# Two transformer layers of attention and expert blocks with sandwich norms

A Trainium2 kernel in Tile, and a series of changes to it. Each change is traced through the code, then its result is given.

The kernel runs four blocks over 1024 tokens, eight tiles of 128: `attention0`, `experts0`, `attention1` and `experts1`, with the residual in `self.x` and block outputs in `self.acc`. Mean terms that the later norms do not see are left out of the residual and added back by `shifted`, which computes `shift` on gpsimd and adds it to `self.x` on the scalar engine. In `experts1`, `crowded` compares the largest count of the first 14 experts with a threshold and loads the result into a register that selects between two paths. `to_slots` fetches 336 gathered rows per expert and scatters the products into two DRAM `sums`; `to_all` runs every token through every expert with its weight. Semaphores and slot waits are derived from tile accesses, and a tile keeps its slot from its first write until all its accessors are done.

## The inputs

The reference program's inputs, by name, type and shape:

~~~text
L0_attn_X: float32 [1, 1024, 256]
L0_attn_ln_w: float32 [256]
L0_attn_ln_b: float32 [256]
L0_attn_W_in: float32 [256, 768]
L0_attn_W_out: float32 [256, 256]
L0_ffn_Wg: float32 [8, 256, 256]
L0_ffn_Wu: float32 [8, 256, 256]
L0_ffn_Wd: float32 [8, 256, 256]
L0_ffn_Ga: float32 [2, 256, 64]
L0_ffn_Gb: float32 [2, 64, 256]
L0_ffn_Ua: float32 [2, 256, 64]
L0_ffn_Ub: float32 [2, 64, 256]
L0_ffn_Da: float32 [2, 256, 64]
L0_ffn_Db: float32 [2, 64, 256]
L0_ffn_Wr: float32 [256, 8]
L0_ffn_temperature: float32 [1]
L1_attn_Wq: float32 [256, 2048]
L1_attn_Wk: float32 [256, 2048]
L1_attn_Wv: float32 [256, 2048]
L1_attn_Wb: float32 [256, 16]
L1_attn_bb: float32 [16]
L1_attn_Wg: float32 [256, 2048]
L1_attn_Wo: float32 [2048, 256]
L1_attn_qconv_w: float32 [2048, 4]
L1_attn_qconv_b: float32 [2048]
L1_attn_kconv_w: float32 [2048, 4]
L1_attn_kconv_b: float32 [2048]
L1_attn_qn_w: float32 [128]
L1_attn_qn_b: float32 [128]
L1_attn_kn_w: float32 [128]
L1_attn_kn_b: float32 [128]
L1_ffn_gate_weight: float32 [16, 256]
L1_ffn_gate_up_weights: float32 [16, 352, 256]
L1_ffn_down_weights: float32 [16, 256, 176]
L1_ffn_shared_gate_up: float32 [704, 256]
L1_ffn_shared_down: float32 [256, 352]
~~~

## The kernel

This version passes the check below. Parts that the changes do not touch are left out, as marked.

~~~python
import math
from contextlib import ExitStack
import concourse.bass as bass
import concourse.tile as tile
from concourse import mybir
from concourse.masks import make_identity
from concourse._compat import with_exitstack
F32, I32, U32 = mybir.dt.float32, mybir.dt.int32, mybir.dt.uint32
AF = mybir.ActivationFunctionType
ALU = mybir.AluOpType
AX = mybir.AxisListType
PSUM = bass.MemoryType.PSUM
P = 128
T = 1024
TT = T // P
HALF = 512
D = 256
KC = D // P
EPS = 1e-5
H = 16
DH = 16
SLOT = 32
ROT = DH // 2
DK = 128
HG = 2
E0, F0, R0, NL = 8, 256, 64, 2
E1, F1, TOP1 = 16, 176, 4
FS = 2 * F1
SP1 = 14
CP, CT = 112, 3
CAP = CP * CT
SLOTS = SP1 * T
SPARE = 16 * T
FD = FS + (E1 - SP1) * F1
FG1 = 4
UNITS = ((0, 2), (2, 2), (4, 4))
L1F = [(lo, min(FG1 * P, FD - lo)) for lo in range(0, FD, FG1 * P)]
FT = F1 - P
UP = 64
GW = 2 * P + UP + FT
SW = KC * GW + 2 * D
S3 = 3
XW, XID, XR = D, D + SP1, D + 16
G_CENTER = 1.0 / math.e
G_LOWER = 0.5 - math.log(4.0 / 3.0)
G_UPPER = 0.5
C_LNW, C_LNB, C_QCW, C_KCW, C_QCB, C_KCB, C_QNW, C_QNB, C_KNW, C_KNB, C_ALL = (
    0, 2, 4, 68, 132, 148, 164, 165, 166, 167, 168,
)
class Net:
    def __init__(self, ctx, tc, a, out):
        self.tc, self.nc, self.a, self.out = tc, tc.nc, a, out
        nc = self.nc
        self.const = ctx.enter_context(tc.tile_pool(name="const", bufs=1))
        self.keep = ctx.enter_context(tc.tile_pool(name="keep", bufs=1))
        self.wpool = ctx.enter_context(tc.tile_pool(name="wts", bufs=2))
        self.small = ctx.enter_context(tc.tile_pool(name="small", bufs=4))
        self.row = ctx.enter_context(tc.tile_pool(name="row", bufs=3))
        self.dram = ctx.enter_context(tc.tile_pool(name="dram", bufs=1, space=bass.MemoryType.DRAM))
        self.x = self.keep.tile([P, TT, D], F32, name="x")
        self.acc = self.keep.tile([P, TT, D], F32, name="acc")
        self.hT = self.keep.tile([P, KC, T], F32, name="hT")
        xin = a["x"].rearrange("(t p) d -> p t d", p=P)
        def load_x(i):
            nc.sync.dma_start(out=self.x[:, 2 * i : 2 * i + 2, :], in_=xin[:, 2 * i : 2 * i + 2, :])
        self.load_x = load_x
        self.cp = self.const.tile([P, C_ALL], F32, name="cp")
# ... lines 68 to 70 left out
        self.ident = self.const.tile([P, P], F32, name="ident")
        make_identity(nc, self.ident)
        self.nhalf = self.const.tile([P, TT], F32, name="nhalf")
        nc.gpsimd.memset(self.nhalf, -0.5)
        self.mv0 = self.const.tile([P, TT, 2], F32, name="mv0")
        self.mvs = self.const.tile([P, 3, TT, 2], F32, name="mvs")
        self.rss = self.const.tile([P, 3, TT], F32, name="rss")
        self.norms = [0] * (TT // 2)
        self.rs0 = self.const.tile([P, TT], F32, name="rs0")
# ... lines 80 to 84 left out
        with tc.tile_pool(name="late", reuse_waits="tile", bufs=1) as late:
            self.w_out = late.tile([P, KC, D], F32, name="w_out")
            self.oT = late.tile([P, H * SLOT // P, T], F32, name="oT")
            with tc.tile_pool(name="awts", reuse_waits="tile", bufs=1) as aw:
                self.w_in = aw.tile([P, KC, 3 * D], F32, name="w_in")
                self.rope = aw.tile([P, TT, 3, ROT], F32, name="rope")
                nc.sync.dma_start(out=self.w_in, in_=a["w_in"].rearrange("(k p) f -> p k f", p=P))
                nc.sync.dma_start(out=self.rope, in_=a["rope"].rearrange("(t p) j c -> p t j c", p=P))
                self.low = aw.tile([NL * R0, 6, D], F32, name="low")
                self.attention0()
            self.experts0()
        with tc.tile_pool(name="route", reuse_waits="tile", bufs=1) as self.route:
# ... lines 97 to 112 left out
    def load_next(self, after=None):
# ... lines 114 to 117 left out
        w = self.wpool.tile([P, 3 * FG1 * D], F32, tag="w", name=f"w_{kind}_{g}")
        def put(at, n, *shape):
            v = w[:, at : at + n]
            if len(shape) == 2:
                return v.rearrange("p (a b) -> p a b", a=shape[0])
            return v.rearrange("p (a b c) -> p a b c", a=shape[0], b=shape[1])
# ... lines 124 to 162 left out
    def scales(self, srcs):
        nc = self.nc
        n = len(srcs)
        mv = self.small.tile([P, n, 2], F32, tag="mv", name="mv")
        for i, src in enumerate(srcs):
            st = self.small.tile([P, 6], F32, tag="st", name="st")
            nc.vector.bn_stats(st, src)
            nc.vector.bn_aggr(mv[:, i, :], st)
        ve, rs, nb = (self.small.tile([P, n], F32, tag=t, name=t) for t in ("ve", "rs", "nb"))
# ... lines 172 to 175 left out
    def pair(self, v, tp):
        return [v[:, 2 * tp + i, :] for i in range(2)]
    def pinned(self, ins):
        return self.tc.keep_in_program_order(ins)
    def turning(self, ps, tp, acc=None):
        nc, pinned = self.nc, self.pinned
        xs, accs = self.pair(self.x, tp), self.pair(self.acc, tp)
        def small(tag, *shape):
            return self.small.tile([P, 2, *shape], F32, tag=tag, name=tag)
        def stats(mv, i, src):
            st = self.small.tile([P, 6], F32, tag="st", name="st")
            pinned(nc.vector.bn_stats(st, src))
            pinned(nc.vector.bn_aggr(mv[:, i, :], st))
        def scale(mv, rs):
            ve = small("ve")
            pinned(nc.vector.tensor_scalar(ve, mv[:, :, 1], EPS, None, ALU.add))
            nc.gpsimd.tensor_tensor(rs, ve, self.nhalf[:, 0:2], ALU.pow)
        n = self.norms[tp]
# ... lines 194 to 202 left out
        yield
        mv2, rs2 = small("mv", 2), small("rs")
        for i, x in enumerate(xs):
            pinned(nc.vector.scalar_tensor_tensor(x, accs[i], rs[:, i : i + 1], x, ALU.mult, ALU.add))
            yield
            stats(mv2, i, x)
            yield
        scale(mv2, rs2)
        yield
        nb = small("nb")
        pinned(nc.vector.scalar_tensor_tensor(nb, mv2[:, :, 0], -1.0, rs2, ALU.mult, ALU.mult))
        yield
        if n == 2:
            h = self.hrow[:, 2 * tp : 2 * tp + 2, 0:D]
        else:
            h = self.row.tile([P, 2, D], F32, tag="h2", name="h")
        for i, x in enumerate(xs):
            nc.scalar.activation(
                h[:, i, :], x, AF.Identity, scale=rs2[:, i : i + 1], bias=nb[:, i : i + 1]
            )
        ps = (yield) or ps
        self.turn(ps, h, tp)
        yield
    SCALED, NORMED, PIECES = 5, 10, 12
    def turn(self, ps, h, tp):
        nc = self.nc
        pt = ps.tile([P, KC, 2, P], F32, tag="b1", name="pt")
# ... lines 230 to 236 left out
        def take(t, n):
            for _ in range(n):
                next(t)
# ... lines 240 to 248 left out
        take(t, self.PIECES - self.SCALED)
        for t in (first, t):
            self.todo.extend([None, None, lambda ps, t=t: t.send(ps)])
    def shifted(self):
        nc = self.nc
        lost = self.route.tile([P, 3, TT], F32, name="lost")
        shift = self.route.tile([P, TT], F32, name="shift")
        nc.gpsimd.tensor_tensor(lost, self.mvs[:, :, :, 0], self.rss, ALU.mult)
        nc.gpsimd.tensor_tensor(shift, lost[:, 0, :], lost[:, 1, :], ALU.add)
        nc.gpsimd.tensor_tensor(shift, shift, lost[:, 2, :], ALU.add)
        nc.gpsimd.tensor_scalar(shift, shift, -1.0, None, ALU.mult)
        def add(tt):
            x = self.x[:, tt, :]
            nc.scalar.activation(x, x, AF.Identity, bias=shift[:, tt : tt + 1])
        return add
    def catch_up(self, ps, n):
        while self.todo and n > 0:
            step = self.todo.pop(0)
            if step is not None:
                step(ps)
            n -= 1
    def turn_out(self, ps, tts):
        nc = self.nc
        rs, nb = self.scales([self.acc[:, tt, :] for tt in tts])
        outv = self.out.rearrange("(t p) d -> p t d", p=P)
        for i, tt in enumerate(tts):
            x, acc = self.x[:, tt, :], self.acc[:, tt, :]
            nc.scalar.activation(
                acc, acc, AF.Identity, scale=rs[:, i : i + 1], bias=nb[:, i : i + 1]
            )
            nc.vector.tensor_tensor(x, x, acc, ALU.add)
            nc.sync.dma_start(out=outv[:, tt, :], in_=x)
    def merged(self, ps):
        nc = self.nc
        views = self.loaded[0]
        for e in range(NL):
            r = slice(e * R0, (e + 1) * R0)
            for i in range(3):
                pl = ps.tile([P, KC, D], F32, tag="b1", name="pl")
# ... lines 288 to 295 left out
    def normed0(self, tts):
# ... lines 297 to 299 left out
        for i, tt in enumerate(tts):
            st = self.small.tile([P, 6], F32, tag="st", name="st")
            nc.vector.bn_stats(st, self.x[:, tt, :])
            nc.vector.bn_aggr(mv[:, i, :], st)
        ve, rsx = (self.small.tile([P, n], F32, tag=t, name=t) for t in ("ve0", "rsx0"))
# ... lines 305 to 307 left out
        for i, tt in enumerate(tts):
            xn = self.row0.tile([P, D], F32, tag="h", bufs=6, name="xn")
# ... lines 310 to 314 left out
    def normed_by_channel(self, tt, xn, ps):
        nc = self.nc
        pt = ps.tile([P, KC, P], F32, tag="b1", name="pt")
        for k in range(KC):
            nc.tensor.transpose(pt[:, k, :], xn[:, k * P : (k + 1) * P], self.ident)
        for k in range(KC):
            nc.scalar.activation(
                self.hT[:, k, tt * P : (tt + 1) * P], pt[:, k, :], AF.Identity,
                scale=self.cp[:, C_LNW + k : C_LNW + k + 1],
                bias=self.cp[:, C_LNB + k : C_LNB + k + 1],
            )
    def project0(self, tt, ps, qk, va, rotate):
        nc = self.nc
        pq = ps.tile([P, 2 * D], F32, tag="b1", name="pq")
        pv = ps.tile([P, D], F32, tag="b1", name="pv")
# ... lines 330 to 337 left out
        ra = self.row0.tile([P, 2 * H, ROT], F32, tag="ra", bufs=2, name="ra")
        rb = self.row0.tile([P, 2 * H, ROT], F32, tag="rb", bufs=2, name="rb")
# ... lines 340 to 344 left out
        if rotate is not nc.vector:
            turn = self.row0.tile([P, 2 * H, ROT], F32, tag="rc", bufs=2, name="rc")
# ... lines 347 to 353 left out
    def attention0(self):
        nc, tc = self.nc, self.tc
        G = P // SLOT
        NG = H // G
        QT = TT // 2
        with ExitStack() as ctx:
            self.row0 = ctx.enter_context(tc.tile_pool(name="a_row", reuse_waits="tile", bufs=2))
            big = ctx.enter_context(tc.tile_pool(name="a_big", reuse_waits="tile", bufs=1))
            qkp = ctx.enter_context(tc.tile_pool(name="a_qk", reuse_waits="tile", bufs=2))
            pp = ctx.enter_context(tc.tile_pool(name="a_p", reuse_waits="tile", bufs=6))
            ps = ctx.enter_context(tc.tile_pool(name="a_ps", reuse_waits="tile", bufs=7, space=PSUM))
            pso = ctx.enter_context(tc.tile_pool(name="a_pso", reuse_waits="tile", bufs=1, space=PSUM))
            qk = big.tile([P, TT, 2, H, SLOT], F32, name="qk")
            va = big.tile([P, TT, H, SLOT], F32, name="va")
            oT = self.oT
            kT = big.tile([P, NG, T], F32, name="kT")
# ... lines 370 to 374 left out
            def turned(dst, g, j, hf):
                pt = ps.tile([P, QT, P], F32, tag="b1", name="pt")
# ... lines 377 to 380 left out
            def rows(j):
                return slice(j * SLOT, (j + 1) * SLOT)
            def half(hf):
                return slice(hf * HALF, (hf + 1) * HALF)
# ... lines 385 to 387 left out
            def unsigned(n):
                qh, g = steps[n]
                raws[n] = qkp.tile([P, HALF], F32, tag="qT", bufs=2, name=f"qT_{qh}_{g}")
                turned(raws[n], g, 0, qh)
            def signed(n):
                qh, g = steps[n]
                ready[qh, g] = qkp.tile([P, HALF], F32, tag="qTm", name=f"qTm_{qh}_{g}")
                turned(ready[qh, g], g, 0, qh)
            def largest(first):
# ... lines 397 to 399 left out
                for n, (qh, g) in enumerate(steps):
                    raw = raws.pop(n)
                    pm = self.small.tile([P, QT, G, 2], F32, tag="pm", bufs=2, name="pm")
                    for s, (kh, tt, pair) in enumerate(order):
                        if n == 0 and s == len(order) // 2:
                            turned(kT[:, 0, half(1)], 0, 1, 1)
                        scs = [ps.tile([P, HALF], F32, tag="b1", name="sc") for _ in range(2)]
# ... lines 407 to 447 left out
            def attend(qh, g, alone):
                qm = ready.pop((qh, g))
                po = []
                def summed(st, pe):
                    def do(c):
                        if st == 0:
                            po.append(pso.tile([P, HALF], F32, tag="po", name="po"))
# ... lines 455 to 471 left out
                for st in range(TT):
                    pe = {}
                    pairs = list(reversed(range(G // 2)))
                    if alone():
                        scs = []
                        for pair in pairs:
                            pe[pair] = pp.tile([P, 2, HALF], F32, tag="pe", name="pe")
                            for i in range(2):
                                scs.append((pair, i, ps.tile([P, HALF], F32, tag="b1", name="sc")))
# ... lines 481 to 488 left out
                    for pair in pairs:
                        pe[pair] = pp.tile([P, 2, HALF], F32, tag="pe", name="pe")
                        for i in range(2):
                            sc = ps.tile([P, HALF], F32, tag="b1", name="sc")
# ... lines 493 to 501 left out
            def finished_slowly():
                for _ in range(6):
                    yield
                for tp in range(QT // 2):
                    cx = self.row.tile([P, 2, H, DH], F32, tag="h2", name="cx")
# ... lines 507 to 514 left out
                    def acc(i):
                        po = ps.tile([P, D], F32, tag="b1", name="po")
                        projected(2 * tp + i, cT[:, :, i, :], po)
# ... lines 518 to 520 left out
            def by_token(tt, dst, ps):
                pt = ps.tile([P, H, SLOT], F32, tag="b1", name="pt")
# ... lines 523 to 527 left out
                rec = self.small.tile([P, H, 1], F32, tag="rec", name="rec")
                self.pinned(nc.vector.reciprocal(rec, pt[:, :, DH : DH + 1]))
                self.pinned(
                    nc.vector.tensor_tensor(dst, pt[:, :, 0:DH], rec.to_broadcast([P, H, DH]), ALU.mult)
                )
            def by_channel(cx, ps):
                cx = cx.rearrange("p i h c -> p i (h c)")
                pc = ps.tile([P, KC, 2, P], F32, tag="b1", name="pc")
# ... lines 536 to 538 left out
                cT = self.row.tile([P, KC, 2, P], F32, tag="cT", bufs=2, name="cT")
                nc.scalar.copy(cT, pc)
                return cT
            def projected(tt, cT, po):
                for k in range(KC):
                    nc.tensor.matmul(
                        po, cT[:, k, :], self.w_out[:, k, :], start=(k == 0), stop=(k == KC - 1)
                    )
                self.pinned(
                    nc.vector.scalar_tensor_tensor(
                        self.acc[:, tt, :], self.x[:, tt, :], self.rs0[:, tt : tt + 1], po,
# ... lines 550 to 552 left out
            def finished(qh):
                tps = range(qh * QT // 2, (qh + 1) * QT // 2)
                cxs = {}
                def one(tp, i, ps):
                    if i == 0:
                        cxs[tp] = self.row.tile([P, 2, H, DH], F32, tag="h2", name="cx")
                    by_token(2 * tp + i, cxs[tp][:, i, :, :], ps)
                def two(tp, ps):
                    cxs[tp] = by_channel(cxs[tp], ps)
                def three(tp, ps):
                    cT = cxs.pop(tp)
                    po = ps.tile([P, 2, D], F32, tag="b1", name="po")
# ... lines 565 to 580 left out
            def project(tt):
                if tt + 1 < TT:
                    self.normed_by_channel(*xns[tt + 1], ps)
                self.project0(tt, ps, qk, va, nc.vector if tt < 6 else nc.gpsimd)
# ... lines 585 to 587 left out
            def beside():
# ... lines 589 to 597 left out
                ve = self.small.tile([P, TT], F32, tag="ve1", bufs=1, name="ve1")
# ... lines 599 to 603 left out
            def pull():
                nonlocal pulled
                pulled += 1
                return next(ahead)
# ... lines 608 to 628 left out
            for _ in after:
                pass
            self.todo.extend(finished(1))
    def first_k(self, pool, sc, n, k):
        nc = self.nc
        sh = [P, TT, n]
        top = pool.tile([P, TT, 8], F32, name="top8")
# ... lines 636 to 638 left out
        within = pool.tile(sh, F32, name="within")
        nc.gpsimd.memset(within, 1.0)
        nc.gpsimd.memset(within[:, :, 0:1], 0.0)
        gt, eq, nth = (pool.tile(sh, F32, name=s) for s in ("gt", "eq", "nth"))
        more = pool.tile([P, TT, 1], F32, name="more")
        nc.vector.tensor_tensor(gt, sc, least, ALU.is_gt)
        nc.vector.tensor_tensor(eq, sc, least, ALU.is_equal)
        nc.vector.tensor_reduce(more, gt, AX.X, ALU.add)
# ... lines 647 to 650 left out
        nc.vector.tensor_tensor(nth, nth, more.to_broadcast(sh), ALU.add)
        nc.vector.scalar_tensor_tensor(eq, nth, float(k), eq, ALU.is_le, ALU.mult)
        nc.vector.tensor_tensor(gt, gt, eq, ALU.add)
        return gt
    def by_token(self, pool, ps, w, n):
        nc = self.nc
        wT = pool.tile([n, T], F32, name="wT")
        for hf in range(2):
            pt = ps.tile([n, 4, P], F32, tag="b1", name="pt")
# ... lines 660 to 663 left out
    def logits(self, ps, wr, n):
        nc = self.nc
        pl = ps.tile([P, TT, n], F32, tag="b1", name="pl")
# ... lines 667 to 673 left out
    def in_dram(self, name, w, n):
        d = self.dram.tile([n, T], F32, name=name)
        self.nc.sync.dma_start(out=d, in_=w)
        return d
    def gated(self, ps, tmp, wg, wu, mid, m, hf, part=None):
# ... lines 679 to 683 left out
        pg = ps.tile([m, n], F32, tag="b1", name="pg")
        pu = ps.tile([m, n], F32, tag="b1", name="pu")
# ... lines 686 to 688 left out
        sg = tmp.tile([m, n], F32, tag="sg", name="sg")
        nc.scalar.activation(sg, pg, AF.Silu)
        nc.vector.tensor_tensor(mid, sg, pu, ALU.mult)
    def down(self, ps, pieces, first, hf=None, then=None, more=None):
        nc = self.nc
        begin, end = (0, TT) if hf is None else (hf * TT // 2, (hf + 1) * TT // 2)
        units = [list(range(tt, tt + 2)) for tt in range(begin, end, 2)]
        for tts in units:
            po = ps.tile([P, len(tts), D], F32, tag="b1", name="po")
            for i, tt in enumerate(tts):
                at = tt - begin
                for n, (left, right) in enumerate(pieces):
                    nc.tensor.matmul(
                        po[:, i, :], left[:, at * P : (at + 1) * P], right,
                        start=(n == 0), stop=(n == len(pieces) - 1),
                    )
            dst = self.acc[:, tts[0] : tts[-1] + 1, :]
            if more is not None:
                nc.vector.tensor_tensor(dst, more[:, tts[0] : tts[-1] + 1, :], po, ALU.add)
            elif first:
                nc.scalar.copy(dst, po)
            else:
                nc.vector.tensor_tensor(dst, dst, po, ALU.add)
            if then is not None:
                then(ps, tts)
    def experts(self, ps, tmp, midp, groups, route, weigh, then):
        nc = self.nc
        def start(g, tiles, hf):
            mid = midp.tile([P, len(tiles), HALF], F32, tag="mid", name=f"mid_{g}_{hf}")
            return g, tiles, hf, mid
        def gates(half, some=slice(None)):
            g, tiles, hf, mid = half
            for i, (wg, wu, right, m, row) in list(enumerate(tiles))[some]:
                self.gated(ps, tmp, wg, wu, mid[0:m, i, :], m, hf)
                self.catch_up(ps, 2)
                if g > 1:
                    weight(half, i)
# ... lines 726 to 732 left out
        def down(*parts):
            pieces = [
                (mid[0:m, i, :], right)
                for _, tiles, _, mid in parts
                for i, (wg, wu, right, m, row) in enumerate(tiles)
            ]
            g, _, hf, _ = parts[-1]
            last = g == len(groups) - 1
            self.down(ps, pieces, g == 0, hf, then if last else None)
            if hf == 1:
                self.load_next()
        a, b = groups[0](), groups[1]()
        halves = {}
        for hf in range(2):
            for g, tiles in ((0, a), (1, b)):
                halves[g, hf] = start(g, tiles, hf)
                if (g, hf) == (1, 1):
                    gates(halves[g, hf], slice(0, -2))
                    next(route)
                    gates(halves[g, hf], slice(-2, None))
                else:
                    gates(halves[g, hf])
            self.catch_up(ps, len(self.todo))
            if hf == 0:
                next(route)
        for g in range(2):
            for hf in range(2):
# ... lines 760 to 780 left out
    def experts0(self):
        nc, tc, a = self.nc, self.tc, self.a
        with ExitStack() as ctx:
            one = ctx.enter_context(tc.tile_pool(name="b_one", reuse_waits="tile", bufs=1))
            midp = ctx.enter_context(tc.tile_pool(name="b_mid", reuse_waits="tile", bufs=4))
            tmp = ctx.enter_context(tc.tile_pool(name="b_tmp", reuse_waits="tile", bufs=3))
            wp = ctx.enter_context(tc.tile_pool(name="b_w", reuse_waits="tile", bufs=4))
            ps = ctx.enter_context(tc.tile_pool(name="b_ps", reuse_waits="tile", bufs=8, space=PSUM))
            wr = one.tile([P, KC, E0], F32, name="wr")
            nc.sync.dma_start(out=wr, in_=a["e0_wr"].rearrange("(k p) e -> p k e", p=P))
            temp = one.tile([P, 1], F32, name="temp")
            nc.sync.dma_start(out=temp, in_=a["e0_t"].partition_broadcast(P))
            spreads = {}
            def route():
                w = self.router0(one, ps, wr, temp)
                yield
                spreads["all"] = self.in_dram("w0", self.by_token(one, ps, w, E0), E0)
                yield
            def weigh(row, m):
                if row not in spreads:
                    t = wp.tile([P, T], F32, tag="w", name="w")
# ... lines 802 to 814 left out
            groups = [lambda g=g: group(g) for g in range(E0 // 2)]
            self.experts(ps, tmp, midp, groups, route(), weigh, self.turn_over)
    def router0(self, one, ps, wr, temp):
        nc = self.nc
        sh = [P, TT, E0]
        def new(name, shape=sh):
            return one.tile(shape, F32, name=name)
# ... lines 822 to 828 left out
        nc.vector.reciprocal(inh, z)
        nc.vector.tensor_scalar(lo, inh, float(G_LOWER), None, ALU.is_ge)
        nc.vector.scalar_tensor_tensor(lo, inh, float(G_UPPER), lo, ALU.is_le, ALU.mult)
        nc.vector.tensor_scalar(dist, inh, float(G_CENTER), None, ALU.subtract)
        nc.vector.scalar_tensor_tensor(dist, dist, -1.0, dist, ALU.mult, ALU.max)
        nc.scalar.activation(w, dist, AF.Exp, scale=-1.0 / 0.1)
        nc.vector.tensor_tensor(w, w, lo, ALU.mult)
        nc.scalar.activation(fb, dist, AF.Exp, scale=-1.0 / 0.3)
        def normed(v, s):
            nc.vector.tensor_scalar(s, s, 1e-8, None, ALU.max)
            nc.vector.reciprocal(s, s)
            nc.vector.tensor_tensor(v, v, s.to_broadcast(sh), ALU.mult)
        def total(v, name):
            s = new(name, [P, TT, 1])
            nc.vector.tensor_reduce(s, v, AX.X, ALU.add)
            return s
# ... lines 845 to 856 left out
    def attention1(self):
        nc, tc, a = self.nc, self.tc, self.a
        C = P
        NC = T // C
        with ExitStack() as ctx:
            one = ctx.enter_context(tc.tile_pool(name="c_one", reuse_waits="tile", bufs=1))
            sp = ctx.enter_context(tc.tile_pool(name="c_st", reuse_waits="tile", bufs=9))
            ps = ctx.enter_context(tc.tile_pool(name="c_ps", reuse_waits="tile", bufs=4, space=PSUM))
            ps2 = ctx.enter_context(tc.tile_pool(name="c_ps2", reuse_waits="tile", bufs=2, space=PSUM))
            idr = one.tile([P, NC, C], F32, name="idr")
            nc.vector.tensor_copy(idr, self.ident.unsqueeze(1).to_broadcast([P, NC, C]))
            wb = one.tile([P, KC, H], F32, name="wb")
            nc.sync.dma_start(out=wb, in_=a["wb"].rearrange("(k p) h -> p k h", p=P))
            bb = one.tile([H, 1], F32, name="bb")
            nc.sync.dma_start(out=bb, in_=a["bb"].unsqueeze(1))
            btok = one.tile([P, NC, H], F32, name="btok")
            rows = self.dram.tile([2, H, T], F32, name="rows")
            two = ctx.enter_context(tc.tile_pool(name="c_two", reuse_waits="tile", bufs=2))
            beta, decay, begin, prod = (
                two.tile([H, NC, C], F32, tag=t, name=s)
                for t, s in (("y", "beta"), ("qg", "decay"), ("sn", "begin"), ("gate", "prod"))
            )
            def flat(v):
                return v.rearrange("h c t -> h (c t)")
            def shares(hf):
                c = slice(hf * HALF, (hf + 1) * HALF)
                pb = ps.tile([H, HALF], F32, tag="b1", name="pb")
                for k in range(KC):
                    nc.tensor.matmul(
                        pb, wb[:, k, :], self.hT[:, k, c], start=(k == 0), stop=(k == KC - 1)
                    )
                nc.scalar.activation(flat(beta)[:, c], pb, AF.Sigmoid, bias=bb)
            nc.gpsimd.memset(begin, 0.0)
            def decays(hf):
                n = slice(hf * NC // 2, (hf + 1) * NC // 2)
                pt = ps.tile([P, NC // 2, H], F32, tag="b1", name="pt")
# ... lines 893 to 905 left out
            def column(at):
                return self.cp[:, at : at + 1]
            def convolved(h, hh, w, cw, cb, nw, nb, z):
                px = ps2.tile([P, T], F32, tag="x2", name="px")
                y = two.tile([P, T], F32, tag="y", name="y")
                def taps(lo, hi):
                    nc.scalar.activation(
                        y[:, lo:hi], px[:, lo:hi], AF.Identity,
                        scale=column(cw + 4 * h + 3), bias=column(cb + h),
                    )
                    for j in range(1, 4):
# ... lines 917 to 937 left out
                st = self.small.tile([P, NC, 6], F32, tag="st8", name="st8")
                for hf in range(2):
                    pt = ps.tile([P, 4, P], F32, tag="b1", name="pt")
# ... lines 941 to 946 left out
                def new(name):
                    return self.small.tile([P, NC], F32, tag=name, name=name)
                d, mean, ve, rs, shift = (new(s) for s in ("d8", "mean8", "ve8", "rs8", "shift8"))
                nc.vector.tensor_tensor(d, st[:, :, 1], st[:, :, 4], ALU.subtract)
                nc.vector.scalar_tensor_tensor(mean, d, -0.5, st[:, :, 1], ALU.mult, ALU.add)
# ... lines 952 to 956 left out
                nc.gpsimd.tensor_tensor(rs, ve, self.nhalf, ALU.pow)
                nc.vector.scalar_tensor_tensor(shift, mean, -1.0, rs, ALU.mult, ALU.mult)
                yield
                sn = two.tile([P, NC, P], F32, tag="sn", name="sn")
                for n in range(NC):
                    nc.scalar.activation(
                        sn[:, n, :], pts[n // 4][:, n % 4, :], AF.Identity,
                        scale=rs[:, n : n + 1], bias=shift[:, n : n + 1],
                    )
                yield
                for hf in range(2):
                    pt = ps.tile([P, 4, P], F32, tag="b1", name="pt")
                    for i in range(4):
                        nc.tensor.transpose(pt[:, i, :], sn[:, hf * 4 + i, :], self.ident)
                    nc.scalar.activation(
                        z[:, hf * HALF : (hf + 1) * HALF], pt.rearrange("p a b -> p (a b)"),
                        AF.Identity, scale=column(nw), bias=column(nb),
                    )
                yield
            groups = {}
            def begin_group(g):
                wq, wk, wv, wg, wo = self.loaded.pop(0)
                og = two.tile([P, HG, T], F32, tag="og", name="og")
                vb = two.tile([P, NC, HG, DK], F32, tag="vb", name="vb")
                groups[g] = (wq, wk, wv, wg, wo, og, vb)
            def values(g):
                wv, vb = groups[g][2], groups[g][6]
                for n in range(0, NC, 2):
                    pv = ps.tile([P, 2, HG, DK], F32, tag="b1", name="pv")
# ... lines 986 to 999 left out
            def enter(h):
# ... lines 1001 to 1004 left out
                kn = two.tile([P, T], F32, tag="kn", name="kn")
                qn = two.tile([P, T], F32, tag="qn", name="qn")
                dec = two.tile([P, NC, C], F32, tag="dec", name="dec")
                spread = two.tile([P, 2, T], F32, tag="spread", name="spread")
                gate = two.tile([P, T], F32, tag="gate", name="gate")
# ... lines 1010 to 1013 left out
                def gated(hf):
                    c = slice(hf * HALF, (hf + 1) * HALF)
                    pg = ps.tile([P, HALF], F32, tag="b1", name="pg")
# ... lines 1017 to 1065 left out
            def tok(n):
                return slice(n * C, (n + 1) * C)
            def attend(h):
# ... lines 1069 to 1071 left out
                qg = two.tile([P, T], F32, tag="qg", name="qg")
# ... lines 1073 to 1075 left out
                def chunks(hf):
                    return enumerate(range(hf * 4, hf * 4 + 4))
                def by_token(hf):
                    pk = ps.tile([P, 4, DK], F32, tag="b1", name="pk")
                    for i, n in chunks(hf):
                        nc.tensor.transpose(pk[:, i, :], kn[:, tok(n)], self.ident)
                    ke = kes[hf] = two.tile([P, 4, DK], F32, tag="ke", name="ke")
# ... lines 1083 to 1085 left out
                def within(hf):
                    nonlocal state
                    psc = ps.tile([P, 4, C], F32, tag="b1", name="psc")
                    for i, n in chunks(hf):
                        nc.tensor.matmul(psc[:, i, :], kn[:, tok(n)], qn[:, tok(n)], start=True, stop=True)
                    pr = prs[hf] = two.tile([P, 4, C], F32, tag="pr", name="pr")
                    nc.vector.tensor_tensor(pr, psc, dec[:, hf * 4 : hf * 4 + 4, :], ALU.mult)
                    pkv = ps.tile([P, 4, DK], F32, tag="b1", name="pkv")
# ... lines 1094 to 1099 left out
                    for i, n in chunks(hf):
                        if n == NC - 1:
                            continue
                        new = sp.tile([P, DK], F32, tag="state", name="state")
# ... lines 1104 to 1111 left out
                def gathered(hf):
                    po = ps.tile([P, 4, C], F32, tag="b1", name="po")
# ... lines 1114 to 1126 left out
                if h == H - 1:
# ... lines 1128 to 1137 left out
                    sums = [ps2.tile([P, 2, HALF], F32, tag="x2", name="sums") for _ in range(2)]
# ... lines 1139 to 1165 left out
            for _ in enter(0):
                pass
            for h in range(H):
                ahead = enter(h + 1) if h + 1 < H else iter(())
                for _ in attend(h):
                    next(ahead, None)
                for _ in ahead:
                    pass
                if h >= 1:
                    self.empty(h - 1)
    def ways(self):
        nc = self.nc
        def new(name, *shape, dtype=F32):
            return self.route.tile([P, *shape], dtype, name=name)
# ... lines 1180 to 1183 left out
        self.slots = self.dram.tile([SLOTS, XR], F32, name="slots")
        self.sums = [self.dram.tile([T, D], F32, name=f"sums_{i}") for i in range(2)]
# ... lines 1186 to 1206 left out
    def slot_rows(self, e):
        return self.slots[e * T : e * T + CAP, :].rearrange("(i p) c -> p i c", p=CP)
    def empty(self, n):
        nc = self.nc
        if n < SP1:
            self.pinned(nc.sync.dma_start(out=self.slot_rows(n), in_=self.blank[0:CP, :, :]))
        if n < TT:
            for d in self.sums:
                self.pinned(nc.sync.dma_start(out=d[n * P : (n + 1) * P, :], in_=self.blank[:, 0, 0:D]))
    def experts1(self):
        nc, tc, a = self.nc, self.tc, self.a
        with ExitStack() as ctx:
            def pool(name, bufs, **more):
                return ctx.enter_context(tc.tile_pool(name=name, reuse_waits="tile", bufs=bufs, **more))
            one, midp, tmp, wp = pool("d_one", 1), pool("d_mid", 1), pool("d_tmp", 3), pool("d_w", 1)
            sw, xsp, tp_, sp, small = (
                pool("d_sw", 2), pool("d_xs", 3), pool("d_xt", 2), pool("d_s", 3), pool("d_small", 2)
            )
            mk = pool("d_mk", 4)
            ps = pool("d_ps", 8, space=PSUM)
            wr = one.tile([P, KC, E1], F32, name="wr")
            nc.sync.dma_start(out=wr, in_=a["e1_wrT"].rearrange("(k p) e -> p k e", p=P))
            rems = [one.tile([P, CAP], F32, name=f"rem_{i}") for i in range(3)]
# ... lines 1230 to 1232 left out
            def load(t):
                lo, n = t * S3, min(S3, SP1 - t * S3)
                w = sw.tile([P, S3, SW], F32, tag="sw", name=f"sw_{t}")
                nc.sync.dma_start(
                    out=w[:, 0:n, :], in_=a["e1_s"][lo : lo + n].rearrange("e p c -> p e c")
                )
                triples[t] = w
# ... lines 1240 to 1245 left out
            def behind(ins, others):
                for name in others:
                    info = mybir.DependencyInfo(mybir.DependencyClass.Sync, mybir.DependencyReason.DATA)
                    tc.add_manual_dep(ins.ins, name, info, reason="the same rows")
            w = one.tile([P, TT, E1], F32, name="w")
            chosen = one.tile([P, TT, E1], F32, name="chosen")
            within = one.tile([P, TT, E1], F32, name="within")
            nc.gpsimd.memset(within, 1.0)
            nc.gpsimd.memset(within[:, :, 0:1], 0.0)
            place = one.tile([P, TT, TOP1], I32, name="place")
            counts = one.tile([P, len(UNITS), E1], F32, name="counts")
            def routed(u):
# ... lines 1258 to 1260 left out
                def new(name, *shape):
                    return small.tile([P, TT // 2, *shape], F32, tag=name, name=name)[:, 0:N]
                v, c = w[:, n, :], chosen[:, n, :]
                pl = ps.tile(sh, F32, tag="b1", name="pl")
# ... lines 1265 to 1282 left out
                eq, nth, more = new("eq", E1), new("nth", E1), new("more", 1)
                nc.vector.tensor_tensor(c, v, least, ALU.is_gt)
                nc.vector.tensor_tensor(eq, v, least, ALU.is_equal)
                nc.vector.tensor_reduce(more, c, AX.X, ALU.add)
# ... lines 1287 to 1290 left out
                nc.vector.tensor_tensor(nth, nth, more.to_broadcast(sh), ALU.add)
                nc.vector.scalar_tensor_tensor(eq, nth, float(TOP1), eq, ALU.is_le, ALU.mult)
                nc.vector.tensor_tensor(c, c, eq, ALU.add)
                nc.vector.tensor_tensor(
# ... lines 1295 to 1301 left out
                pr = ps.tile(sh, F32, tag="b1", name="pr")
# ... lines 1303 to 1320 left out
                nc.vector.tensor_scalar(
                    place[:, n, :], first[:, :, 0:TOP1], -1.0, float(SPARE), ALU.mult, ALU.add
                )
                for i in range(N):
# ... lines 1325 to 1337 left out
            def crowded():
                pc = ps.tile([P, E1], F32, tag="b1", name="pc")
                for u in range(len(UNITS)):
                    nc.tensor.matmul(
                        pc, self.ones, counts[:, u, :], start=(u == 0), stop=(u == len(UNITS) - 1)
                    )
                most = one.tile([P, 1], F32, name="most")
                nc.vector.tensor_reduce(most, pc[:, 0:SP1], AX.X, ALU.max)
                over = one.tile([P, 1], I32, name="over")
                nc.vector.tensor_scalar(over, most, 100.0, None, ALU.is_gt)
                return nc.values_load(
                    over[0:1, 0:1], min_val=0, max_val=1,
                    skip_runtime_bounds_check_because="the result of a comparison",
                )
            spread = {}
            def spreads():
                n = E1 - SP1
                wT = one.tile([n, T], F32, name="wT")
                for hf in range(2):
                    pt = ps.tile([n, 4, P], F32, tag="b1", name="pt")
# ... lines 1358 to 1361 left out
                for lo in range(FS // P * P, FD, P):
                    m = min(P, FD - lo)
                    t = wp.tile([P, T], F32, name=f"w_{lo}")
# ... lines 1365 to 1384 left out
            mids = [
                midp.tile([P, -(-FD // P), HALF], F32, name=f"mid_{hf}") for hf in range(2)
            ]
            def gates(i, hf, part=None):
                wg, wu, right, m, lo = tiles[i]
                self.gated(ps, tmp, wg, wu, mids[hf][0:m, i, :], m, hf, part)
# ... lines 1391 to 1414 left out
            spreads()
            gates(2, 1)
            full = crowded()
            for i in range(3, len(tiles)):
                gates(i, 1)
            shift = self.shifted()
            def weighted(hf):
                for i, (wg, wu, right, m, lo) in enumerate(tiles):
                    if lo in spread:
                        v = mids[hf][0:m, i, :]
                        nc.vector.tensor_tensor(
                            v, v, spread[lo][0:m, hf * HALF : (hf + 1) * HALF], ALU.mult
                        )
            def products(hf):
                return [(mids[hf][0:m, i, :], right) for i, (wg, wu, right, m, lo) in enumerate(tiles)]
            def silu_times(g, pg, pu, mid):
                nc.scalar.activation(g, pg, AF.Silu)
                nc.vector.tensor_tensor(mid, g, pu, ALU.mult)
            def gated(e, right, n, mid, rem):
                wg, _ = weights(e)
                outs = []
                for lo, m in ((0, P), (P, P), (2 * P, UP + FT)):
                    p = ps.tile([m, n], F32, tag="b1", name="pe")
# ... lines 1438 to 1442 left out
                g = sp.tile([P, 2, CAP], F32, tag="g", name="g")
# ... lines 1444 to 1446 left out
            def to_slots():
                rows, marks, turned, inner, added = {}, {}, {}, {}, {}
                def fetch(e):
                    rows[e] = xsp.tile([CP, CT, XR], F32, tag="xs", name="xs")
                    nc.sync.dma_start(out=rows[e], in_=self.slot_rows(e))
                def turn(e):
                    xT = turned[e] = tp_.tile([P, KC, CAP], F32, tag="xT", name="xT")
                    for k in range(KC):
                        pt = ps.tile([P, CAP], F32, tag="b1", name="pt")
# ... lines 1456 to 1464 left out
                    share = mk.tile([CP, CT, 1], F32, tag="share", name="share")
                    number = mk.tile([CP, CT, 1], I32, tag="number", name="number")
# ... lines 1467 to 1470 left out
                def middle(e):
                    mid = sp.tile([P, CAP], F32, tag="mid", name="mid")
                    inner[e] = mid, rems[e % 3]
                    xT = turned.pop(e)
                    gated(e, lambda k: xT[:, k, :], CAP, mid, rems[e % 3])
                def out(e):
                    share, number = marks.pop(e)
                    wd = weights(e)[1]
                    ys = sp.tile([CP, CT, D], F32, tag="ys", name="ys")
                    for lo in range(0, CT, 2):
                        n = min(2, CT - lo)
                        po = ps.tile([CP, n, D], F32, tag="b1", name="po")
                        for i in range(n):
                            c = slice((lo + i) * CP, (lo + i + 1) * CP)
                            for f in range(2):
                                nc.tensor.matmul(
                                    po[:, i, :], inner[e][f][:, c], wd[:, f, :],
                                    start=(f == 0), stop=(f == 1),
                                )
                        for i in range(n):
                            nc.scalar.activation(
                                ys[:, lo + i, :], po[:, i, :], AF.Copy,
                                scale=share[:, lo + i, :],
                            )
                    for i in range(CT):
                        sent = nc.gpsimd.indirect_dma_start(
                            out=self.sums[e % 2][:, :],
                            out_offset=bass.IndirectOffsetOnAxis(
                                ap=number[:, i, :].bitcast(U32), axis=0
                            ),
                            in_=ys[:, i, :], in_offset=None, bounds_check=T - 1,
                            oob_is_err=False, compute_op=ALU.add,
                        )
                        tc.declare_no_dep(
                            sent.ins, group=f"added_{e}", reason="an expert has a token once"
                        )
                        tc.add_to_no_dep_group(f"added_{e}", sent.ins)
                        behind(sent, added.get(e - 2, ()))
                        added.setdefault(e, []).append(sent.ins.name)
# ... lines 1510 to 1515 left out
                for e in range(SP1):
# ... lines 1517 to 1520 left out
                    middle(e)
                    if e > 0:
                        out(e - 1)
                    if e in (3, 4):
                        weighted(e - 3)
                    if 0 <= e - 3 < TT:
                        shift(e - 3)
                    if e > 0 and e % S3 == 0 and (e // S3 + 1) * S3 < SP1:
                        load(e // S3 + 1)
                out(SP1 - 1)
                last = (SP1 - 1) % 2
                halves = [slice(hf * TT // 2, (hf + 1) * TT // 2) for hf in range(2)]
# ... lines 1533 to 1546 left out
                def plus(dst, x, y):
                    nc.vector.tensor_tensor(dst, x, y, ALU.add)
# ... lines 1549 to 1552 left out
                    self.turn_out(ps, [tts.start, tts.start + 1])
                for tts in pairs[2:]:
                    plus(other[:, tts, :], other[:, tts, :], got[:, tts, :])
                self.down(ps, products(1), True, 1, lambda ps, tts: self.turn_out(ps, tts), other)
            def to_all():
                for tt in range(TT):
                    shift(tt)
                for hf in range(2):
                    weighted(hf)
                    self.down(ps, products(hf), True, hf)
                for e in range(SP1):
                    if e % S3 == 0:
                        load(e // S3)
                    wd = weights(e)[1]
                    for q in range(TT // 2):
                        n = 2 * P
                        mid = sp.tile([P, CAP], F32, tag="mid", name="mid")
                        rem = rems[(TT // 2 * e + q) % 3]
                        gated(e, lambda k: self.hT[:, k, q * n : (q + 1) * n], n, mid[:, 0:n], rem)
                        for i in range(2):
                            tt = 2 * q + i
                            po = ps.tile([P, D], F32, tag="b1", name="po")
                            for f, left in enumerate((mid, rem)):
                                nc.tensor.matmul(
                                    po, left[:, i * P : (i + 1) * P], wd[:, f, :],
                                    start=(f == 0), stop=(f == 1),
                                )
                            acc = self.acc[:, tt, :]
                            nc.vector.scalar_tensor_tensor(
                                acc, po, self.hrow[:, tt, XW + e : XW + e + 1], acc, ALU.mult, ALU.add
                            )
                for tp in range(TT // 2):
                    self.turn_out(ps, [2 * tp, 2 * tp + 1])
# ... lines 1586 to 1590 left out
def sandwich_kernel(ctx: ExitStack, tc: tile.TileContext, a, out):
    Net(ctx, tc, a, out)
# ... lines 1593 to 1605 left out
    def swap(v):
        return v.transpose(0, 2, 1)
    def by_channel(v):
        return v.reshape(H, DK, -1).transpose(1, 0, 2).reshape(DK, -1)
# ... lines 1610 to 1648 left out
def kernel(**inputs):
# ... lines 1650 to 1653 left out
    aps = {
        k: nc.dram_tensor(f"in_{k}", v.shape, mybir.dt.from_np(v.dtype), kind="ExternalInput").ap()
        for k, v in arrays.items()
    }
    out = nc.dram_tensor("out_y", (T, D), F32, kind="ExternalOutput").ap()
# ... lines 1659 to 1663 left out
~~~

## The check

Each version is built for the chip and then run in the instruction-level simulator with its race detector on. The run must end, and the outputs must be finite and agree with the reference within bounds. A version can fail by a data race (a PSUM bank conflict among them), a semaphore race, a deadlock, NaN or inf, wrong values, a read of memory that it has not written, or a refusal by the build. The simulator fills memory that was never written with NaN and refuses most reads of bytes that still belong to an earlier tile. Tile gives a tile its slot at its first write; tiles of one tag take their slots in the order in which the code first writes them, while other ready work may be reordered; a deadlock over slots is found when the kernel is built.

## Change 1, to the kernel above

~~~diff
--- before.py
+++ after.py
@@ -251,8 +251,8 @@
             self.todo.extend([None, None, lambda ps, t=t: t.send(ps)])
     def shifted(self):
         nc = self.nc
-        lost = self.route.tile([P, 3, TT], F32, name="lost")
-        shift = self.route.tile([P, TT], F32, name="shift")
+        lost = self.small.tile([P, 3, TT], F32, tag="lost", bufs=1, name="lost")
+        shift = self.small.tile([P, TT], F32, tag="shift", bufs=1, name="shift")
         nc.gpsimd.tensor_tensor(lost, self.mvs[:, :, :, 0], self.rss, ALU.mult)
         nc.gpsimd.tensor_tensor(shift, lost[:, 0, :], lost[:, 1, :], ALU.add)
         nc.gpsimd.tensor_tensor(shift, shift, lost[:, 2, :], ALU.add)
@@ -1344,7 +1344,7 @@
                 most = one.tile([P, 1], F32, name="most")
                 nc.vector.tensor_reduce(most, pc[:, 0:SP1], AX.X, ALU.max)
                 over = one.tile([P, 1], I32, name="over")
-                nc.vector.tensor_scalar(over, most, 100.0, None, ALU.is_gt)
+                nc.vector.tensor_scalar(over, most, float(CAP), None, ALU.is_gt)
                 return nc.values_load(
                     over[0:1, 0:1], min_val=0, max_val=1,
                     skip_runtime_bounds_check_because="the result of a comparison",
~~~

The change allocates `lost` and `shift` from `self.small` with one buffer per tag instead of from `self.route`, and raises the `crowded` threshold from 100.0 to `float(CAP)`. Two things are to be checked: whether the single `lost` and `shift` slots stay valid until the last `shift(tt)` reads them, and whether `to_slots` handles every expert count up to `CAP` within the rows of `slot_rows`.

One call of `shifted` takes one tile of tag `lost` and one of tag `shift`; the norm in `convolved` uses the separate tag `shift8`. `lost` is read by the two `ALU.add` lines. `shift` is written by three gpsimd lines before the branch and then read as `bias` by `add`: in `to_all` for `tt` 0 to 7, in `to_slots` for `e` 3 to 10, again tiles 0 to 7. A slot is released only after all accessors of its tile, so `lost` keeps its values through the second `ALU.add` line, after which nothing reads it, and `shift` keeps its values through the last `shift(tt)`.

`CAP` is 112 * 3 = 336, and `ALU.is_gt` leaves a count of 336 to `to_slots`. `slot_rows(e)` covers rows `e * T` to `e * T + CAP`, 336 of the 1024 rows an expert owns. `fetch` reads all of them as `[CP, CT, XR]`, `mid` is `[P, CAP]`, and `out` takes blocks of 2 and 1 times 112 rows, then scatters three blocks. So 336 rows serve at most 336 tokens, and no row of another expert is touched.

Verdict: it passes the check.

Result: the version passed the check.

## Change 2, to the kernel above

~~~diff
--- before.py
+++ after.py
@@ -1344,7 +1344,7 @@
                 most = one.tile([P, 1], F32, name="most")
                 nc.vector.tensor_reduce(most, pc[:, 0:SP1], AX.X, ALU.max)
                 over = one.tile([P, 1], I32, name="over")
-                nc.vector.tensor_scalar(over, most, 100.0, None, ALU.is_gt)
+                nc.vector.tensor_scalar(over, most, float(CAP), None, ALU.is_gt)
                 return nc.values_load(
                     over[0:1, 0:1], min_val=0, max_val=1,
                     skip_runtime_bounds_check_because="the result of a comparison",
~~~

The change raises the threshold in `crowded` from 100.0 to `float(CAP)`, leaving everything else as it was. Two things are to be checked: whether every row of `slots` and `sums` that `to_slots` reads has been written for any count up to `CAP`, and whether `shift`, a `self.route` tile written before the branch, still holds its values when `to_slots` calls `shift(e - 3)`.

`attention1` calls `self.empty(h - 1)` for `h` 1 to 15, so `n` runs from 0 to 14. For `n < SP1` it copies `self.blank` over `slot_rows(n)`, 336 rows for each of 14 experts. For `n < TT` it writes 128 rows of both `sums`, 8 * 128 = 1024 rows each. `fetch` reads the same `slot_rows(e)`, and the scatter is bounded by `T - 1`. `slots` and `sums` are tiles of `self.dram`, so their accesses are tracked and come behind these copies. A count equal to `CAP` is not greater than 336.0, goes to `to_slots`, and has 336 rows. Every row read has been written.

`shift` is finished by `nc.gpsimd.tensor_scalar(shift, shift, -1.0, None, ALU.mult)` and afterwards only read, as the `bias` of `add`. `shift(e - 3)` runs for `e` 3 to 10, tiles 0 to 7. The slot in `self.route` is released only after all accessors of the tile, the eighth activation among them, so each call reads the finished values.

Verdict: it passes the check.

Result: the version passed the check.

## Change 3, on top of change 1

~~~diff
--- before.py
+++ after.py
@@ -1344,7 +1344,7 @@
                 most = one.tile([P, 1], F32, name="most")
                 nc.vector.tensor_reduce(most, pc[:, 0:SP1], AX.X, ALU.max)
                 over = one.tile([P, 1], I32, name="over")
-                nc.vector.tensor_scalar(over, most, float(CAP), None, ALU.is_gt)
+                nc.vector.tensor_scalar(over, most, 100.0, None, ALU.is_gt)
                 return nc.values_load(
                     over[0:1, 0:1], min_val=0, max_val=1,
                     skip_runtime_bounds_check_because="the result of a comparison",
~~~

The change sets the threshold in `crowded` back from `float(CAP)` to 100.0, with `lost` and `shift` still allocated from `self.small`. Two things are to be checked: whether `to_all` gives the reference result for every count that now selects it, and whether the one-buffer `lost` and `shift` tiles in `self.small` remain allocated and unchanged until the `shift(tt)` calls in `to_all` have read them.

`to_all` loops `e` over 14 experts and `q` over 4, and each step takes `n = 2 * P` = 256 columns of `self.hT`, so every expert sees all 1024 tokens. The step writes `mid[:, 0:n]` and a `rem`, both inside tiles 336 wide. `self.down(ps, products(hf), True, hf)` first sets `self.acc` by copy, tiles 0 to 3 and then 4 to 7. Each expert's `po` is then scaled by `self.hrow[:, tt, XW + e : XW + e + 1]` and added once per tile. No index or extent depends on a count, so any count above 100 gets the full weighted sum; a smaller one goes to `to_slots`, with 336 rows.

`shifted` is called once, before the branch, and takes one `lost` and one `shift` from `self.small`. `lost` is consumed by the two `ALU.add` lines. `shift` is complete after the `-1.0` multiply and then only read. Its slot is released after all accessors, which include the eight `shift(tt)` reads at the head of `to_all`, so these find it allocated and unchanged.

Verdict: it passes the check.

Result: the version passed the check.

## Change 4, on top of change 3

~~~diff
--- before.py
+++ after.py
@@ -257,10 +257,9 @@
         nc.gpsimd.tensor_tensor(shift, lost[:, 0, :], lost[:, 1, :], ALU.add)
         nc.gpsimd.tensor_tensor(shift, shift, lost[:, 2, :], ALU.add)
         nc.gpsimd.tensor_scalar(shift, shift, -1.0, None, ALU.mult)
-        def add(tt):
+        for tt in range(TT):
             x = self.x[:, tt, :]
-            nc.scalar.activation(x, x, AF.Identity, bias=shift[:, tt : tt + 1])
-        return add
+            self.pinned(nc.scalar.activation(x, x, AF.Identity, bias=shift[:, tt : tt + 1]))
     def catch_up(self, ps, n):
         while self.todo and n > 0:
             step = self.todo.pop(0)
@@ -1417,7 +1416,7 @@
             full = crowded()
             for i in range(3, len(tiles)):
                 gates(i, 1)
-            shift = self.shifted()
+            self.shifted()
             def weighted(hf):
                 for i, (wg, wu, right, m, lo) in enumerate(tiles):
                     if lo in spread:
@@ -1523,8 +1522,6 @@
                         out(e - 1)
                     if e in (3, 4):
                         weighted(e - 3)
-                    if 0 <= e - 3 < TT:
-                        shift(e - 3)
                     if e > 0 and e % S3 == 0 and (e // S3 + 1) * S3 < SP1:
                         load(e // S3 + 1)
                 out(SP1 - 1)
@@ -1555,8 +1552,6 @@
                     plus(other[:, tts, :], other[:, tts, :], got[:, tts, :])
                 self.down(ps, products(1), True, 1, lambda ps, tts: self.turn_out(ps, tts), other)
             def to_all():
-                for tt in range(TT):
-                    shift(tt)
                 for hf in range(2):
                     weighted(hf)
                     self.down(ps, products(hf), True, hf)
~~~

The change makes `shifted` apply all eight pinned shifts to `self.x` at once, before the branch, and removes the calls in `to_slots` and `to_all`. Two things are to be checked: whether the pinned activations can keep program order on their engine without waiting on anything ordered after them, and whether each tile of `self.x` is shifted exactly once before `turn_out` reads it on either path.

`shifted` holds no `yield`, so the call `self.shifted()` runs its loop at that point. Each of the eight activations reads one column of `shift` and one tile of `self.x`, and writes that same tile. Its inputs come from the three gpsimd lines just above and from writers of `self.x` that stand earlier in the code. The eight touch eight different tiles, so none needs another's result, and program order puts `tt` behind `tt - 1`, never behind later ones. One call takes one `lost` and one `shift`, whose last readers all lie before the branch, so no slot wait points forward either. The pinned sequence can always advance.

The loop covers `tt` 0 to 7, which is `TT`. The diff deletes `shift(e - 3)` from `to_slots` and the `shift(tt)` loop from `to_all`, so neither path repeats the add. `turn_out` reads `x = self.x[:, tt, :]` inside the paths, and the tracked access to that tile orders it behind the activation. Each tile arrives shifted once on both paths.

Verdict: it passes the check.

Result: the version passed the check.

## Change 5, on top of change 1

~~~diff
--- before.py
+++ after.py
@@ -257,10 +257,11 @@
         nc.gpsimd.tensor_tensor(shift, lost[:, 0, :], lost[:, 1, :], ALU.add)
         nc.gpsimd.tensor_tensor(shift, shift, lost[:, 2, :], ALU.add)
         nc.gpsimd.tensor_scalar(shift, shift, -1.0, None, ALU.mult)
-        def add(tt):
+        for tt in range(TT):
             x = self.x[:, tt, :]
-            nc.scalar.activation(x, x, AF.Identity, bias=shift[:, tt : tt + 1])
-        return add
+            yield
+            self.pinned(nc.scalar.activation(x, x, AF.Identity, bias=shift[:, tt : tt + 1]))
+        yield
     def catch_up(self, ps, n):
         while self.todo and n > 0:
             step = self.todo.pop(0)
@@ -1417,7 +1418,8 @@
             full = crowded()
             for i in range(3, len(tiles)):
                 gates(i, 1)
-            shift = self.shifted()
+            shifting = self.shifted()
+            next(shifting)
             def weighted(hf):
                 for i, (wg, wu, right, m, lo) in enumerate(tiles):
                     if lo in spread:
@@ -1523,8 +1525,8 @@
                         out(e - 1)
                     if e in (3, 4):
                         weighted(e - 3)
-                    if 0 <= e - 3 < TT:
-                        shift(e - 3)
+                    if e >= 3:
+                        next(shifting, None)
                     if e > 0 and e % S3 == 0 and (e // S3 + 1) * S3 < SP1:
                         load(e // S3 + 1)
                 out(SP1 - 1)
@@ -1555,8 +1557,8 @@
                     plus(other[:, tts, :], other[:, tts, :], got[:, tts, :])
                 self.down(ps, products(1), True, 1, lambda ps, tts: self.turn_out(ps, tts), other)
             def to_all():
-                for tt in range(TT):
-                    shift(tt)
+                for _ in self.shifted():
+                    pass
                 for hf in range(2):
                     weighted(hf)
                     self.down(ps, products(hf), True, hf)
~~~

The change turns `shifted` into a generator of pinned shifts, started before the branch, stepped in `to_slots`, and called afresh in `to_all`. Two things are to be checked: whether the second `lost` and `shift` tiles can take their one-buffer slots in `self.small` given where the first tiles' readers lie, and whether either path shifts each tile of `self.x` exactly once.

`next(shifting)` stops at the first `yield`, after the first `lost` and `shift` are written before the branch. That `lost` is last read by `nc.gpsimd.tensor_tensor(shift, shift, lost[:, 2, :], ALU.add)`, also before the branch, so its slot comes free for the second `lost`. The first `shift` has eight more readers, the pinned activations, and `next(shifting, None)` places them inside the branch, in `to_slots`.

`to_all` calls `self.shifted()` again, and there `nc.gpsimd.tensor_tensor(shift, lost[:, 0, :], lost[:, 1, :], ALU.add)` is the first write of a second `shift`. The tag has one slot. Instructions inside a branch cannot be interleaved with those outside, so the release of a tile taken outside and read in an arm follows the whole branch. The write waits for the slot, the slot for that release, the release for the branch, and the branch contains the write: two tiles, one slot.

The steps `e` 3 to 10 make eight shifts and the fresh generator makes eight, one per tile on either path. The circle over `shift` remains.

Verdict: it deadlocks.

Result: the version deadlocked.

~~~text
DeadlockException: Deadlock detected!
Tile shift_9251 (needed by I-9253, InstTensorTensor from kernel.py::257) is waiting for a slot of tag 'shift' (without tag= or offset=, a tile's tag is its name) of pool 'small' (bufs=1); all of that tag's slots are held by shift_8334.
If the tiles on a line above must be live at the same time, raise bufs= for their tag or give some of them another tag.
  line 1661, in kernel: with tile.TileContext(nc) as tc:
~~~

## Change 6, to the kernel above

~~~diff
--- before.py
+++ after.py
@@ -257,10 +257,11 @@
         nc.gpsimd.tensor_tensor(shift, lost[:, 0, :], lost[:, 1, :], ALU.add)
         nc.gpsimd.tensor_tensor(shift, shift, lost[:, 2, :], ALU.add)
         nc.gpsimd.tensor_scalar(shift, shift, -1.0, None, ALU.mult)
-        def add(tt):
+        for tt in range(TT):
             x = self.x[:, tt, :]
-            nc.scalar.activation(x, x, AF.Identity, bias=shift[:, tt : tt + 1])
-        return add
+            yield
+            self.pinned(nc.scalar.activation(x, x, AF.Identity, bias=shift[:, tt : tt + 1]))
+        yield
     def catch_up(self, ps, n):
         while self.todo and n > 0:
             step = self.todo.pop(0)
@@ -1417,7 +1418,8 @@
             full = crowded()
             for i in range(3, len(tiles)):
                 gates(i, 1)
-            shift = self.shifted()
+            shifting = self.shifted()
+            next(shifting)
             def weighted(hf):
                 for i, (wg, wu, right, m, lo) in enumerate(tiles):
                     if lo in spread:
@@ -1523,8 +1525,8 @@
                         out(e - 1)
                     if e in (3, 4):
                         weighted(e - 3)
-                    if 0 <= e - 3 < TT:
-                        shift(e - 3)
+                    if e >= 3:
+                        next(shifting, None)
                     if e > 0 and e % S3 == 0 and (e // S3 + 1) * S3 < SP1:
                         load(e // S3 + 1)
                 out(SP1 - 1)
@@ -1555,8 +1557,8 @@
                     plus(other[:, tts, :], other[:, tts, :], got[:, tts, :])
                 self.down(ps, products(1), True, 1, lambda ps, tts: self.turn_out(ps, tts), other)
             def to_all():
-                for tt in range(TT):
-                    shift(tt)
+                for _ in self.shifted():
+                    pass
                 for hf in range(2):
                     weighted(hf)
                     self.down(ps, products(hf), True, hf)
~~~

The change makes `shifted` a generator whose pinned shifts `to_slots` steps through, while `to_all` runs a second call of it, with `lost` and `shift` still in `self.route`. Two things are to be checked: whether the `next(shifting, None)` calls reach all eight tiles of `self.x` before `turn_out`, and whether the second call's tiles can obtain slots in `self.route` while the first call's tiles have readers in `to_slots`.

`next(shifting)` before the branch runs to the `yield` for `tt` 0. In `to_slots` the call at `e` = 3 issues shift 0 and stops at the next `yield`, and `e` = 10 issues shift 7. The calls at 11 to 13 issue nothing more. Eight tiles are shifted inside the loop, and `turn_out` comes after it, so this count holds.

`self.route` is opened with `bufs=1`, and `lost` and `shift` each have one slot. The first `lost` is last read before the branch by the add of `lost[:, 2, :]`, so the second `lost` can follow it. The first `shift` is read by the eight activations inside the branch. Its release waits for all of them, and being outside the branch it cannot be interleaved with the arms, so it follows the whole branch.

In `to_all` the line `nc.gpsimd.tensor_tensor(shift, lost[:, 0, :], lost[:, 1, :], ALU.add)` first writes a second `shift`. That write needs the only slot, the slot needs the release, the release needs the branch finished, and the branch holds the write. Nothing in this circle can go first.

Verdict: it deadlocks.

Result: the version deadlocked.

~~~text
DeadlockException: Deadlock detected!
Tile shift_9251 (needed by I-9253, InstTensorTensor from kernel.py::257) is waiting for a slot of tag 'shift' (without tag= or offset=, a tile's tag is its name) of pool 'route' (bufs=1); all of that tag's slots are held by shift_8334.
If the tiles on a line above must be live at the same time, raise bufs= for their tag or give some of them another tag.
  line 1661, in kernel: with tile.TileContext(nc) as tc:
~~~
